# A change to a kernel

A Trainium2 kernel in Tile for eight cores. Each change is traced through the code before it is run; then its result is given, and at the end why.

## The inputs

From the reference program:

~~~python
kernel_name = 'mk_conv_seq_d2_conv_nchw512_956cf8'
~~~

The reference program's inputs, by name, type and shape, before any split over the cores:

~~~text
x: bfloat16 [8, 512, 32, 32]
L0_conv_Wq: bfloat16 [512, 512]
L0_conv_bq: bfloat16 [512]
L0_conv_Wk: bfloat16 [512, 512]
L0_conv_bk: bfloat16 [512]
L0_conv_Wv: bfloat16 [512, 512]
L0_conv_bv: bfloat16 [512]
L0_conv_Wo: bfloat16 [512, 512]
L0_conv_bo: bfloat16 [512]
L0_conv_gamma: bfloat16 [512]
L0_conv_beta: bfloat16 [512]
L1_conv_gamma: bfloat16 [512]
L1_conv_beta: bfloat16 [512]
L1_conv_wq: bfloat16 [512, 512]
L1_conv_bq: bfloat16 [512]
L1_conv_wk: bfloat16 [512, 512]
L1_conv_bk: bfloat16 [512]
L1_conv_wv: bfloat16 [512, 512]
L1_conv_bv: bfloat16 [512]
L1_conv_wp: bfloat16 [512, 512]
L1_conv_bp: bfloat16 [512]
~~~

## The kernel

This version passes the check below.

~~~python
from concourse import bass, mybir
from concourse.kernels.custom_comms.mesh import tile_mesh_allgather_device
from concourse.masks import make_identity
from concourse.replica_groups import get_dma_mask_from_physical, logical_to_physical_core_id
BF = mybir.dt.bfloat16
F32 = mybir.dt.float32
AF = mybir.ActivationFunctionType
ALU = mybir.AluOpType
ENG = mybir.EngineType
AX = mybir.AxisListType
P = 128
C = 512
N = 1024
CC = 4
NH = 8
HD = 64
EPS = 1e-5
SAFE = 64.0
GS = 2
GROUPS = [list(range(8))]
BLOCKS = [(0, 256), (256, 256), (512, 256), (768, 256)]
PIECES = [(0, 0, 4), (1, 0, 4), (2, 0, 2), (2, 2, 4), (3, 0, 1), (3, 1, 2), (3, 2, 3), (3, 3, 4)]
def input_shard_spec():
    return {"x": (("core_a", "core_b", "hbm"), None, None, None)}
def kernel(tc, ins, outs):
    nc = tc.nc
    out_v = outs[0].rearrange("r (a p) h w -> p (r a) (h w)", p=P)
    out_r = outs[0].rearrange("r (a p) h w -> p r a (h w)", p=P)
    x_v = ins["x"][0].rearrange("(a p) h w -> p a (h w)", p=P)
    def nat(name):
        return ins[name].rearrange("(a p) c -> p a c", p=P)
    with (
        tc.sbuf_pool(name="keep", bufs=1) as keep,
        tc.sbuf_pool(name="small", bufs=4) as small,
        tc.psum_pool(name="pss", bufs=3) as pss,
        tc.psum_pool(name="psm", bufs=2) as psm,
        tc.manual_schedule(engines={ENG.PE, ENG.Activation}),
    ):
        def s_tile():
            return pss.tile([P, 2, 512], F32, name="s")
        def m_tile(shape, dt=F32):
            return psm.tile(shape, dt, name="m", tag="m")
        xs = keep.tile([P, CC, N], BF, name="xs")
        qT = [keep.tile([P, N], BF, name=f"qT{p}") for p in range(4)]
        kT = [keep.tile([P, N], BF, name=f"kT{p}") for p in range(4)]
        V = keep.tile([P, 8, NH, HD + 1], BF, name="V")
        WoT = keep.tile([P, CC, C], BF, name="WoT")
        MT = keep.tile([P, CC, C], BF, name="MT")
        WpT = keep.tile([P, CC, C], BF, name="WpT")
        x1 = keep.tile([P, CC, N], BF, name="x1")
        cols = keep.tile([P, 40], F32, name="cols")
        colsb = keep.tile([P, 40], BF, name="colsb")
        idn = keep.tile([P, P], BF, name="idn")
        onesc = keep.tile([P, P], BF, name="onesc")
        ones = keep.tile([P, P], BF, name="ones")
        gmat = keep.tile([P, P], F32, name="gmat")
        nhalf = keep.tile([P, CC], F32, name="nhalf")
        hmat = keep.tile([P, P], F32, name="hmat")
        onesf = keep.tile([P, P], F32, name="onesf")
        idnf = keep.tile([P, P], F32, name="idnf")
        okc = keep.tile([P, 4], F32, name="okc")
        bq2 = keep.tile([P, CC], F32, name="bq2")
        bv2 = keep.tile([P, CC], F32, name="bv2")
        bv2b = keep.tile([P, CC], BF, name="bv2b")
        bo2 = keep.tile([P, CC], F32, name="bo2")
        u1 = keep.tile([P, CC], F32, name="u1")
        bp2 = keep.tile([P, CC], F32, name="bp2")
        A1 = keep.tile([P, CC], F32, name="A1")
        B1 = keep.tile([P, CC], F32, name="B1")
        VEC = ["L0_conv_gamma", "L0_conv_beta", "L0_conv_bq", "L0_conv_bv", "L0_conv_bo", "L1_conv_gamma", "L1_conv_beta", "L1_conv_bq", "L1_conv_bv", "L1_conv_bp"]
        ix = {n: i * 4 for i, n in enumerate(VEC)}
        def col(name, a):
            return cols[:, ix[name] + a: ix[name] + a + 1]
        def colb(name, a):
            return colsb[:, ix[name] + a: ix[name] + a + 1]
        def gn_affine(pool, gps):
            gam = cols[:, ix["L1_conv_gamma"]:ix["L1_conv_gamma"] + 4].unsqueeze(2)
            bet = cols[:, ix["L1_conv_beta"]:ix["L1_conv_beta"] + 4].unsqueeze(2)
            gs = pool.tile([P, CC, 2], F32, name="gs")
            nc.vector.tensor_copy(gs[:], gps[:])
            gv = pool.tile([P, CC, 1], F32, name="gv")
            m3 = pool.tile([P, CC, 1], F32, name="m3")
            nc.vector.tensor_tensor(m3[:], gs[:, :, 0:1], gs[:, :, 0:1], ALU.mult)
            nc.vector.scalar_tensor_tensor(gv[:], gs[:, :, 1:2], EPS, m3[:], op0=ALU.add, op1=ALU.subtract)
            nc.gpsimd.tensor_tensor(gv[:], gv[:], nhalf[:].unsqueeze(2), ALU.pow)
            nc.vector.scalar_tensor_tensor(m3[:], gs[:, :, 0:1], -1.0, gam, op0=ALU.mult, op1=ALU.mult)
            nc.vector.tensor_tensor(A1[:].unsqueeze(2), gv[:], gam, ALU.mult)
            nc.vector.tensor_tensor(m3[:], m3[:], gv[:], ALU.mult)
            nc.vector.tensor_tensor(B1[:].unsqueeze(2), m3[:], bet, ALU.add)
        with tc.sbuf_pool(name="l0", bufs=1) as l0, tc.sbuf_pool(name="ptp", bufs=4) as ptp:
            WqT = l0.tile([P, CC, C], BF, name="WqT")
            WkT = l0.tile([P, CC, C], BF, name="WkT")
            WvT = l0.tile([P, CC, C], BF, name="WvT")
            wv1 = l0.tile([P, CC, C], BF, name="wv1")
            wp1T = l0.tile([P, CC, C], BF, name="wp1T")
            wq1 = l0.tile([P, CC, C], BF, name="wq1")
            wk1 = l0.tile([P, CC, C], BF, name="wk1")
            xn = l0.tile([P, CC, N], BF, name="xn")
            o_sb = [l0.tile([P, 8, P], BF, name=f"o{p}") for p in range(4)]
            oT = [l0.tile([P, N], BF, name=f"oT{p}") for p in range(4)]
            vta = l0.tile([12, P], BF, name="vta")
            vtb = l0.tile([28, P], BF, name="vtb")
            def vec_load(i):
                t, j = (vta, i) if i < 3 else (vtb, i - 3)
                nc.sync.dma_start(out=t[4 * j:4 * j + 4, :], in_=ins[VEC[i]].rearrange("(a p) -> a p", p=P))
            for c in range(CC):
                nc.sync.dma_start(out=xs[:, c, :], in_=x_v[:, c, :])
            for i in range(3):
                vec_load(i)
            nc.sync.dma_start(out=wq1[:], in_=nat("L1_conv_wq"))
            nc.sync.dma_start(out=wk1[:], in_=nat("L1_conv_wk"))
            nc.sync.dma_start_transpose(out=WqT[:], in_=ins["L0_conv_Wq"][:, :])
            nc.sync.dma_start_transpose(out=WkT[:], in_=ins["L0_conv_Wk"][:, :])
            nc.sync.dma_start_transpose(out=WvT[:], in_=ins["L0_conv_Wv"][:, :])
            for i in range(3, len(VEC)):
                vec_load(i)
            nc.sync.dma_start_transpose(out=WoT[:], in_=ins["L0_conv_Wo"][:, :])
            nc.sync.dma_start_transpose(out=wp1T[:], in_=ins["L1_conv_wp"][:, :])
            nc.sync.dma_start(out=wv1[:], in_=nat("L1_conv_wv"))
            nc.vector.memset(onesc[:], 1.0 / C)
            warm = l0.tile([P, 512], BF, name="warm")
            nc.vector.memset(warm[:], 0.0)
            nc.vector.memset(ones[:], 1.0)
            nc.vector.memset(nhalf[:], -0.5)
            epst = l0.tile([P, 1], F32, name="epst")
            nc.vector.memset(epst[:], EPS)
            lnw = l0.tile([P, 1], F32, name="lnw")
            nc.scalar.activation(lnw[:], epst[:], AF.Ln)
            def warm_pe(k):
                w = s_tile()
                for i in range(k):
                    nc.tensor.matmul(w[:, i % 2, :], onesc[:], warm[:], start=True, stop=True)
            make_identity(nc, idn[:])
            nc.vector.memset(gmat[:], 1.0 / 16)
            g3 = gmat[:].rearrange("p (g i) -> p g i", i=16)
            nc.gpsimd.affine_select(out=g3, in_=g3, compare_op=ALU.is_ge, fill=0.0, base=0,
                                    pattern=[[-16, 8], [0, 16]], channel_multiplier=1)
            nc.gpsimd.affine_select(out=g3, in_=g3, compare_op=ALU.is_ge, fill=0.0, base=15,
                                    pattern=[[16, 8], [0, 16]], channel_multiplier=-1)
            nc.vector.memset(hmat[:], 0.0)
            nc.vector.memset(onesf[:], 1.0)
            nc.gpsimd.tensor_copy(idnf[:], idn[:])
            for j in range(2):
                nc.vector.memset(hmat[j * HD:(j + 1) * HD, j * HD:(j + 1) * HD], HD ** -0.5)
            nc.vector.memset(V[:, :, :, HD:HD + 1], 1.0)
            sq = l0.tile([P, CC, N], BF, name="sq")
            warm_pe(6)
            mean_ps, ex2_ps = s_tile(), s_tile()
            for c in range(CC):
                nc.vector.tensor_tensor(sq[:, c, :], xs[:, c, :], xs[:, c, :], ALU.mult)
            def stat_mm(ps, src, c):
                for h in range(2):
                    nc.tensor.matmul(ps[:, h, :], onesc[:], src[:, c, h * 512:(h + 1) * 512],
                                     start=(c == 0), stop=(c == CC - 1))
            for ps, src, c in ((mean_ps, xs, 0), (ex2_ps, sq, 0), (mean_ps, xs, 1), (mean_ps, xs, 2), (ex2_ps, sq, 1),
                               (mean_ps, xs, 3), (ex2_ps, sq, 2), (ex2_ps, sq, 3)):
                stat_mm(ps, src, c)
            def vec_cols(t, o, n):
                m = m_tile([P, n], BF)
                nc.tensor.transpose(m[:], t[:], idn[0:n, 0:n])
                nc.vector.tensor_copy(cols[:, o:o + n], m[:])
                nc.vector.tensor_copy(colsb[:, o:o + n], m[:])
            vec_cols(vta, 0, 12)
            warm_pe(6)
            mean = l0.tile([P, N], BF, name="mean")
            msq = l0.tile([P, 2, 512], F32, name="msq")
            var = [l0.tile([P, 512], F32, name=f"var{h}") for h in range(2)]
            rstd = [l0.tile([P, 512], BF, name=f"rstd{h}") for h in range(2)]
            for h in range(2):
                nc.scalar.activation(msq[:, h, :], mean_ps[:, h, :], AF.Square)
            for h in range(2):
                nc.scalar.copy(mean[:, h * 512:(h + 1) * 512], mean_ps[:, h, :])
            for h in range(2):
                nc.vector.scalar_tensor_tensor(var[h][:], ex2_ps[:, h, :], 0.0, msq[:, h, :],
                                               op0=ALU.max, op1=ALU.subtract)
                nc.vector.tensor_scalar(var[h][:], var[h][:], 0.0, None, op0=ALU.max)
            for h in range(2):
                nc.scalar.activation(var[h][:], var[h][:], AF.Ln, bias=epst[:])
            for h in range(2):
                nc.scalar.activation(rstd[h][:], var[h][:], AF.Exp, scale=-0.5)
            for h in range(2):
                sl = slice(h * 512, (h + 1) * 512)
                for c in range(CC):
                    (nc.vector, nc.gpsimd)[h].tensor_tensor(xn[:, c, sl], xs[:, c, sl], mean[:, sl], ALU.subtract)
                    nc.vector.tensor_scalar(xn[:, c, sl], xn[:, c, sl], col("L0_conv_gamma", c), None, op0=ALU.mult)
                for c in range(CC):
                    nc.vector.tensor_tensor(xn[:, c, sl], xn[:, c, sl], rstd[h][:], ALU.mult)
            gm = {}
            kS = sq
            def qk_quantum(p, which, h):
                w, dst = ((WqT, qT), (WkT, kT))[which]
                m = m_tile([P, 512])
                for c in range(CC):
                    nc.tensor.matmul(m[:], w[:, c, p * P:(p + 1) * P], xn[:, c, h * 512:(h + 1) * 512],
                                     start=(c == 0), stop=(c == CC - 1))
                if p == 0 and which == 0:
                    nc.scalar.activation(dst[p][:, h * 512:(h + 1) * 512], m[:], AF.Identity, bias=bq2[:, p:p + 1])
                elif p == 0:
                    nc.scalar.copy(dst[p][:, h * 512:(h + 1) * 512], m[:])
                elif which == 0:
                    nc.vector.tensor_scalar(dst[p][:, h * 512:(h + 1) * 512], m[:], bq2[:, p:p + 1], None, op0=ALU.add)
                else:
                    nc.vector.tensor_copy(dst[p][:, h * 512:(h + 1) * 512], m[:])
                if h == 0:
                    gm[p, which] = small.tile([P, 2], F32, name=f"gm{which}")
                nc.vector.tensor_reduce(gm[p, which][:, h:h + 1], dst[p][:, h * 512:(h + 1) * 512], axis=AX.X,
                                        op=ALU.max, apply_absolute_value=True)
            def guard(p):
                gq, gk = gm[p, 0], gm[p, 1]
                mq = small.tile([P, 1], F32, name="mq")
                nc.vector.tensor_tensor(mq[:], gq[:, 0:1], gq[:, 1:2], ALU.max)
                prod = small.tile([P, 1], F32, name="prod")
                nc.vector.tensor_scalar(prod[:], gk[:, 0:1], gk[:, 1:2], mq[:], op0=ALU.max, op1=ALU.mult)
                m = m_tile([P, 1])
                nc.tensor.matmul(m[:], hmat[:], prod[:], start=True, stop=True)
                nc.vector.tensor_scalar(okc[:, p:p + 1], m[:], SAFE, None, op0=ALU.is_le)
                for h in range(2):
                    nc.vector.tensor_scalar(kS[:, p, h * 512:(h + 1) * 512], kT[p][:, h * 512:(h + 1) * 512],
                                            okc[:, p:p + 1], None, op0=ALU.mult)
            def v_quantum(nt):
                m = m_tile([P, 512])
                for c in range(CC):
                    nc.tensor.matmul(m[:], xn[:, c, nt * P:(nt + 1) * P], WvT[:, c, :],
                                     start=(c == 0), stop=(c == CC - 1))
                nc.vector.tensor_copy(V[:, nt, :, 0:HD], m[:].rearrange("p (h d) -> p h d", d=HD))
            PT = {}
            def s_unit_mm(p, h, kt):
                s = s_tile()
                for j in range(2):
                    nc.tensor.matmul(s[:, j, :], kS[j * HD:(j + 1) * HD, p, kt * P:(kt + 1) * P],
                                     qT[p][j * HD:(j + 1) * HD, h * 512:(h + 1) * 512], start=True, stop=True)
                return s
            def s_unit_exp(s, p, h, kt):
                if (p, h) not in PT:
                    PT[p, h] = ptp.tile([P, 8, 2, 512], BF, name="PT")
                nc.scalar.activation(PT[p, h][:, kt, :, :], s[:], AF.Exp, scale=HD ** -0.5)
            def pv_quantum(p, h, j):
                m = m_tile([P, 4, HD + 1])
                for qt in range(4):
                    for kt in range(8):
                        nc.tensor.matmul(m[:, qt, :], PT[p, h][:, kt, j, qt * P:(qt + 1) * P],
                                         V[:, kt, 2 * p + j, :], start=(kt == 0), stop=(kt == 7))
                rd = small.tile([P, 4, 1], F32, name="rd")
                nc.vector.reciprocal(rd[:], m[:, :, HD:HD + 1])
                nc.vector.tensor_tensor(o_sb[p][:, h * 4:(h + 1) * 4, j * HD:(j + 1) * HD], m[:, :, 0:HD],
                                        rd[:].to_broadcast([P, 4, HD]), ALU.mult)
            def t_quantum(p, h):
                m = m_tile([P, 4, P], BF)
                for qt in range(4):
                    nc.tensor.transpose(m[:, qt, :], o_sb[p][:, h * 4 + qt, :], idn[:])
                nc.vector.tensor_copy(oT[p][:, h * 512:(h + 1) * 512], m[:].rearrange("p a b -> p (a b)"))
            def fold2(dst, lhs, rhs, c0):
                m = s_tile()
                for i in range(2):
                    c = c0 + i
                    for a in range(CC):
                        nc.tensor.matmul(m[:, i, :], lhs[:, a, c * P:(c + 1) * P], rhs[:, a, :],
                                         start=(a == 0), stop=(a == CC - 1))
                nc.scalar.copy(dst[:, c0:c0 + 2, :], m[:])
            def bias_fold(dst, w, vec, add):
                m = m_tile([P, CC])
                for oc in range(CC):
                    for a in range(CC):
                        nc.tensor.matmul(m[:, oc:oc + 1], w[:, a, oc * P:(oc + 1) * P],
                                         vec[:, a:a + 1] if isinstance(vec, bass.AP) else colb(vec, a),
                                         start=(a == 0), stop=(a == CC - 1))
                if add is None:
                    nc.vector.tensor_copy(dst[:], m[:])
                else:
                    nc.vector.tensor_tensor(dst[:], m[:], cols[:, ix[add]:ix[add] + 4], ALU.add)
            def qk_fill(p):
                return [lambda p=p, w=w, h=h: qk_quantum(p, w, h) for h in range(2) for w in range(2)]
            def v_fill(lo, hi):
                return [lambda nt=nt: v_quantum(nt) for nt in range(lo, hi)]
            def pv_fill(p, h):
                return [lambda p=p, h=h, j=j: pv_quantum(p, h, j) for j in range(2)]
            def t_fill(p, h):
                return [lambda p=p, h=h: t_quantum(p, h)]
            fold2(MT, wq1, wk1, 0)
            bias_fold(bq2, WqT, "L0_conv_beta", "L0_conv_bq")
            qk_quantum(0, 0, 0)
            qk_quantum(0, 1, 0)
            v_quantum(0)
            qk_quantum(0, 1, 1)
            qk_quantum(0, 0, 1)
            for nt in range(1, 4):
                v_quantum(nt)
            guard(0)
            v_quantum(4)
            fills = []
            def at(pos, f):
                fills.append((pos, f))
            def gd(p):
                return lambda: guard(p)
            f = qk_fill(1)
            v = v_fill(5, 8)
            c = pv_fill(0, 0)
            for pos, q in ((2, v[0]), (4, f[0]), (4, f[1]), (6, f[2]), (8, f[3]), (8, v[1]), (10, v[2]), (12, c[0]),
                           (12, gd(1)), (14, c[1]), (16, lambda: vec_cols(vtb, 12, 28))):
                at(pos, q)
            for p in (1, 2):
                f, b_, c = qk_fill(p + 1), pv_fill(p - 1, 1), pv_fill(p, 0)
                for pos, q in ((2, t_fill(p - 1, 0)[0]), (2, f[0]), (4, b_[0]), (4, f[1]), (6, f[2]), (8, f[3]), (8, b_[1]),
                               (10, c[0]), (12, t_fill(p - 1, 1)[0]), (12, gd(p + 1)), (14 if p == 1 else 18, c[1])):
                    at(16 * p + pos, q)
            bfold = [lambda: (bias_fold(bv2, WvT, "L0_conv_beta", "L0_conv_bv"),
                              nc.vector.tensor_copy(bv2b[:], bv2[:])),
                     lambda: bias_fold(bo2, WoT, bv2b[:], "L0_conv_bo")]
            wo0 = [lambda oc=oc: wo_quantum(oc, 0) for oc in range(CC)]
            b_, c = pv_fill(2, 1), pv_fill(3, 0)
            for pos, q in ((52, b_[0]), (52, t_fill(2, 0)[0]), (54, b_[1]), (56, bfold[0]), (56, t_fill(2, 1)[0]),
                           (58, c[0]), (58, bfold[1]), (60, c[1]), (62, t_fill(3, 0)[0]), (62, wo0[0]),
                           (64, wo0[1]), (64, wo0[2]), (64, wo0[3])):
                at(pos, q)
            stats = l0.tile([P, CC, 2, 6], F32, name="stats")
            def wo_quantum(oc, h):
                m = m_tile([P, 512])
                for p in range(4):
                    nc.tensor.matmul(m[:], WoT[:, p, oc * P:(oc + 1) * P], oT[p][:, h * 512:(h + 1) * 512],
                                     start=(p == 0), stop=(p == 3))
                sl = slice(h * 512, (h + 1) * 512)
                nc.vector.scalar_tensor_tensor(x1[:, oc, sl], m[:], bo2[:, oc:oc + 1], xs[:, oc, sl],
                                               op0=ALU.add, op1=ALU.add)
                nc.vector.bn_stats(stats[:, oc, h, :], x1[:, oc, sl])
            units = [(p, h, kt) for p in range(4) for h in range(2) for kt in range(8)]
            done = 0
            for g in range(0, 64, GS):
                grp = units[g:g + GS]
                ss = [s_unit_mm(*u) for u in grp]
                for sg, u in zip(ss, grp):
                    s_unit_exp(sg, *u)
                while done < len(fills) and fills[done][0] <= min(g + GS, 64):
                    fills[done][1]()
                    done += 1
            assert done == len(fills)
            for j in range(2):
                pv_quantum(3, 1, j)
            fold2(MT, wq1, wk1, 2)
            t_quantum(3, 1)
            for oc in range(CC):
                wo_quantum(oc, 1)
            mv = l0.tile([P, CC, 2], F32, name="mv")
            for oc in range(CC):
                nc.vector.bn_aggr(mv[:, oc, :], stats[:, oc, :, :])
            m2 = l0.tile([P, CC, 1], F32, name="m2")
            nc.vector.tensor_tensor(m2[:], mv[:, :, 0:1], mv[:, :, 0:1], ALU.mult)
            nc.vector.tensor_tensor(mv[:, :, 1:2], mv[:, :, 1:2], m2[:], ALU.add)
            fold2(WpT, wv1, wp1T, 0)
            gps = m_tile([P, CC, 2])
            nc.tensor.matmul(gps[:].rearrange("p a b -> p (a b)"), gmat[:], mv[:].rearrange("p a b -> p (a b)"),
                             start=True, stop=True)
            fold2(WpT, wv1, wp1T, 2)
            bias_fold(u1, wk1, "L1_conv_bq", None)
            bias_fold(bp2, wp1T, "L1_conv_bv", "L1_conv_bp")
            gn_affine(l0, gps)
        with (
            tc.sbuf_pool(name="l1", bufs=1, reuse_waits="tile") as l1,
            tc.sbuf_pool(name="l1b", bufs=2, reuse_waits="tile") as l1b,
        ):
            h1 = [l1.tile([P, N], BF, name=f"h1_{c}") for c in range(CC)]
            q1 = [l1.tile([P, N], BF, name=f"q1_{c}") for c in range(CC)]
            v1 = l1.tile([P, 8, C], BF, name="v1")
            sc1 = l1.tile([P, 1], F32, name="sc1")
            sq1 = l1.tile([P, 2, CC, N], BF, name="sq1")
            xr = l1.tile([P, CC, N], BF, name="xr")
            P1 = [l1.tile([P, 8, nb], BF, name=f"P1_{b}") for b, (n0, nb) in enumerate(BLOCKS)]
            ob = [l1.tile([P, hi - lo, BLOCKS[b][1]], BF, name=f"ob_{i}") for i, (b, lo, hi) in enumerate(PIECES)]
            gath = [l1.tile([P, 7, hi - lo, BLOCKS[b][1]], BF, name=f"ga_{i}") for i, (b, lo, hi) in enumerate(PIECES)]
            def make_h1():
                for h in range(2):
                    sl = slice(h * 512, (h + 1) * 512)
                    for c in range(CC):
                        if c % 2 == 0:
                            nc.vector.tensor_scalar(h1[c][:, sl], x1[:, c, sl], A1[:, c:c + 1], B1[:, c:c + 1],
                                                    op0=ALU.mult, op1=ALU.add)
                        else:
                            nc.scalar.activation(h1[c][:, sl], x1[:, c, sl], AF.Identity,
                                                 scale=A1[:, c:c + 1], bias=B1[:, c:c + 1])
            make_h1()
            def q1_quantum(oc, h):
                m = m_tile([P, 512])
                for c in range(CC):
                    nc.tensor.matmul(m[:], MT[:, c, oc * P:(oc + 1) * P], h1[c][:, h * 512:(h + 1) * 512],
                                     start=(c == 0), stop=(c == CC - 1))
                nc.vector.tensor_scalar(q1[oc][:, h * 512:(h + 1) * 512], m[:], u1[:, oc:oc + 1], None, op0=ALU.add)
            def v1_quantum(nt):
                m = m_tile([P, 512])
                for c in range(CC):
                    nc.tensor.matmul(m[:], h1[c][:, nt * P:(nt + 1) * P], WpT[:, c, :],
                                     start=(c == 0), stop=(c == CC - 1))
                nc.scalar.copy(v1[:, nt, :], m[:])
            def make_q1():
                for h in range(2):
                    for oc in range(CC):
                        q1_quantum(oc, h)
                for c in range(CC):
                    nc.vector.tensor_scalar(xr[:, c, :], x1[:, c, :], bp2[:, c:c + 1], None, op0=ALU.add)
            make_q1()
            def s1_unit(b, u):
                n0, nb = BLOCKS[b]
                per = 512 // nb
                s = s_tile()
                for i in range(2 * per):
                    mt = u * 2 * per + i
                    for c in range(CC):
                        nc.tensor.matmul(s[:, i // per, (i % per) * nb:(i % per + 1) * nb],
                                         h1[c][:, mt * P:(mt + 1) * P], q1[c][:, n0:n0 + nb],
                                         start=(c == 0), stop=(c == CC - 1))
                nc.scalar.activation(
                    P1[b][:, u * 2 * per:(u + 1) * 2 * per, :].rearrange("p a n -> p (a n)"),
                    s[:].rearrange("p a n -> p (a n)"), AF.Exp, scale=sc1[:])
            rds = {}
            def den1(b):
                n0, nb = BLOCKS[b]
                d = m_tile([P, nb])
                if b < nblk - 1:
                    t4 = l1b.tile([P, 4, nb], BF, name="t4")
                    nc.vector.tensor_tensor(t4[:], P1[b][:, 0:4, :], P1[b][:, 4:8, :], ALU.add)
                    t2 = l1b.tile([P, 2, nb], BF, name="t2")
                    nc.vector.tensor_tensor(t2[:], t4[:, 0:2, :], t4[:, 2:4, :], ALU.add)
                    t1 = l1b.tile([P, 1, nb], BF, name="t1")
                    nc.vector.tensor_tensor(t1[:], t2[:, 0:1, :], t2[:, 1:2, :], ALU.add)
                    nc.tensor.matmul(d[:], ones[:], t1[:, 0, :], start=True, stop=True)
                else:
                    for mt in range(8):
                        nc.tensor.matmul(d[:], ones[:], P1[b][:, mt, :], start=(mt == 0), stop=(mt == 7))
                rds[b] = l1b.tile([P, nb], F32, name="rden")
                nc.vector.reciprocal(rds[b][:], d[:])
            def pv1(b, oc, npo):
                n0, nb = BLOCKS[b]
                m = m_tile([P, npo, nb])
                for i in range(npo):
                    for mt in range(8):
                        nc.tensor.matmul(m[:, i, :], v1[:, mt, (oc + i) * P:(oc + i + 1) * P], P1[b][:, mt, :],
                                         start=(mt == 0), stop=(mt == 7))
                t = l1b.tile([P, npo, nb], BF, name="t")
                nc.vector.tensor_tensor(t[:], m[:], rds[b][:].unsqueeze(1).to_broadcast([P, npo, nb]), ALU.mult)
                i, lo = next((i, lo) for i, (pb, lo, hi) in enumerate(PIECES) if pb == b and lo <= oc < hi)
                nc.vector.tensor_tensor(ob[i][:, oc - lo:oc - lo + npo, :], t[:], xr[:, oc:oc + npo, n0:n0 + nb], ALU.add)
            nblk = len(BLOCKS)
            nu = [8 * nb // 1024 for _, nb in BLOCKS]
            for i, src in enumerate((h1, q1)):
                for c in range(CC):
                    nc.scalar.activation(sq1[:, i, c, :], src[c][:], AF.Square)
            for nt in range(4):
                v1_quantum(nt)
            nrm = m_tile([P, 2, 8])
            for i in range(2):
                for nt in range(8):
                    for c in range(CC):
                        nc.tensor.matmul(nrm[:, i, nt:nt + 1], sq1[:, i, c, nt * P:(nt + 1) * P], ones[:, 0:1],
                                         start=(c == 0), stop=(c == CC - 1))
            nmax = l1.tile([P, 2], F32, name="nmax")
            nc.vector.tensor_reduce(nmax[:], nrm[:], axis=AX.X, op=ALU.max)
            gmax = l1.tile([1, 2], F32, name="gmax")
            v1_quantum(4)
            ntr = m_tile([1, 2, P])
            for i in range(2):
                nc.tensor.transpose(ntr[:, i, :], nmax[:, i:i + 1], idnf[:])
            okps = m_tile([1, 4])
            nc.tensor.matmul(okps[:], onesf[:, 0:1], okc[:], start=True, stop=True)
            nc.vector.tensor_reduce(gmax[:], ntr[:], axis=AX.X, op=ALU.max)
            okall = l1.tile([1, 5], F32, name="okall")
            nc.vector.tensor_scalar(gmax[:], gmax[:], 1e15, None, op0=ALU.min)
            nc.vector.tensor_scalar(gmax[:, 0:1], gmax[:, 0:1], gmax[:, 1:2], None, op0=ALU.mult)
            nc.vector.tensor_scalar(okall[:, 4:5], gmax[:, 0:1], SAFE * SAFE * C, None, op0=ALU.is_le)
            for nt in range(5, 7):
                v1_quantum(nt)
            okb = m_tile([P, 1])
            nc.tensor.matmul(okb[:], onesf[0:1, :], okall[:, 4:5], start=True, stop=True)
            nc.vector.tensor_scalar(sc1[:], okb[:], C ** -0.5, None, op0=ALU.mult)
            v1_quantum(7)
            nc.vector.tensor_scalar(okall[:, 0:4], okps[:], P - 0.5, None, op0=ALU.is_ge)
            okm = l1.tile([1, 1], F32, name="okm")
            nc.vector.tensor_reduce(okm[:], okall[:], axis=AX.X, op=ALU.min)
            okr = l1.tile([1, 8, 1], F32, name="okr")
            tile_mesh_allgather_device(tc, okr[:], okm[:], "R p f -> S p R f", replica_groups=GROUPS)
            nc.vector.tensor_reduce(okm[:], okr[:].rearrange("p r f -> p (r f)"), axis=AX.X, op=ALU.min)
            oki = l1.tile([1, 1], mybir.dt.int32, name="oki")
            nc.vector.tensor_copy(oki[:], okm[:])
            all_safe = nc.values_load(oki[0:1, 0:1], min_val=0, max_val=1)
            s1_unit(0, 0)
            s1_unit(0, 1)
            for b in range(nblk):
                if b + 1 < nblk:
                    s1_unit(b + 1, 0)
                    den1(b)
                    pv1(b, 0, 2)
                    s1_unit(b + 1, 1)
                    pv1(b, 2, 2)
                else:
                    den1(b)
                    for oc in range(CC):
                        pv1(b, oc, 1)
            with tc.collective(replica_groups=GROUPS, shared_outs=[g[:] for g in gath], sems=len(PIECES)) as cc:
                for arm in tc.SwitchCoreId([ENG.Pool, ENG.SP], n=128):
                    rank = arm.logical % 8
                    base = arm.logical - rank
                    if rank == 0:
                        cc.wait_entry_barrier(synchronizes=[g[:] for g in gath])
                        inc = sum(bin(get_dma_mask_from_physical(logical_to_physical_core_id(base + r), arm.pa.phys)).count("1")
                                  for r in range(1, 8))
                        for i, (b, lo, hi) in enumerate(PIECES):
                            n0, nb = BLOCKS[b]
                            cc.wait_inc(cc.sems[i], inc, acquire=[gath[i][:]])
                            nc.sync.dma_start(out=out_v[:, lo:hi, n0:n0 + nb], in_=ob[i][:])
                            if hi - lo == CC:
                                nc.sync.dma_start(out=out_v[:, 4:32, n0:n0 + nb],
                                                  in_=gath[i][:].rearrange("p r a n -> p (r a) n"))
                            else:
                                for a in range(lo, hi):
                                    nc.sync.dma_start(out=out_r[:, 1:8, a, n0:n0 + nb], in_=gath[i][:, :, a - lo, :])
                    else:
                        dst = logical_to_physical_core_id(base)
                        mask = get_dma_mask_from_physical(arm.pa.phys, dst)
                        for i in range(len(PIECES)):
                            cc.remote_dma(gath[i][:, rank - 1, :, :], ob[i][:], remote_sem=cc.sems[i],
                                          pid=dst % 8, routing_id=arm.pa.rid, dma_engine_mask=mask)
            with tc.If(all_safe == 0):
                with tc.sbuf_pool(name="slow", bufs=2) as sl2:
                    o2 = sq1[:, 0, :, :].rearrange("p a (t d) -> p a t d", d=P)
                    every = sq1[:, 1, :, :].rearrange("p a n -> p (a n)").rearrange("p (r f) -> p r f", r=8)
                    def softmax_T(s, scale):
                        mx = sl2.tile([P, 1], F32, name="mx")
                        nc.vector.tensor_reduce(mx[:], s[:].rearrange("p a n -> p (a n)"), axis=AX.X, op=ALU.max)
                        nc.vector.tensor_scalar(mx[:], mx[:], -scale, None, op0=ALU.mult)
                        e = sl2.tile([P, N], BF, name="e")
                        nc.scalar.activation(e[:], s[:].rearrange("p a n -> p (a n)"), AF.Exp, scale=scale, bias=mx[:])
                        m = m_tile([P, 8, P], BF)
                        for kt in range(8):
                            nc.tensor.transpose(m[:, kt, :], e[:, kt * P:(kt + 1) * P], idn[:])
                        pt = sl2.tile([P, 8, P], BF, name="pt")
                        nc.vector.tensor_copy(pt[:], m[:])
                        return pt
                    for p in range(4):
                        for j in range(2):
                            for qt in range(8):
                                s = s_tile()
                                for h in range(2):
                                    nc.tensor.matmul(s[:, h, :], qT[p][j * HD:(j + 1) * HD, qt * P:(qt + 1) * P],
                                                     kT[p][j * HD:(j + 1) * HD, h * 512:(h + 1) * 512],
                                                     start=True, stop=True)
                                pt = softmax_T(s, HD ** -0.5)
                                m = m_tile([P, HD + 1])
                                for kt in range(8):
                                    nc.tensor.matmul(m[:], pt[:, kt, :], V[:, kt, 2 * p + j, :],
                                                     start=(kt == 0), stop=(kt == 7))
                                rd = sl2.tile([P, 1], F32, name="srd")
                                nc.vector.reciprocal(rd[:], m[:, HD:HD + 1])
                                nc.vector.tensor_scalar(o2[:, p, qt, j * HD:(j + 1) * HD], m[:, 0:HD], rd[:], None,
                                                        op0=ALU.mult)
                    for p in range(4):
                        m = m_tile([P, 8, P], BF)
                        for qt in range(8):
                            nc.tensor.transpose(m[:, qt, :], o2[:, p, qt, :], idn[:])
                        nc.vector.tensor_copy(q1[p][:], m[:].rearrange("p a b -> p (a b)"))
                    st2 = sl2.tile([P, CC, 2, 6], F32, name="st2")
                    mv2 = sl2.tile([P, CC, 2], F32, name="mv2")
                    for oc in range(CC):
                        for h in range(2):
                            sl = slice(h * 512, (h + 1) * 512)
                            m = m_tile([P, 512])
                            for p in range(4):
                                nc.tensor.matmul(m[:], WoT[:, p, oc * P:(oc + 1) * P], q1[p][:, sl],
                                                 start=(p == 0), stop=(p == 3))
                            nc.vector.scalar_tensor_tensor(x1[:, oc, sl], m[:], bo2[:, oc:oc + 1], xs[:, oc, sl],
                                                           op0=ALU.add, op1=ALU.add)
                            nc.vector.bn_stats(st2[:, oc, h, :], x1[:, oc, sl])
                        nc.vector.bn_aggr(mv2[:, oc, :], st2[:, oc, :, :])
                    m4 = sl2.tile([P, CC, 1], F32, name="m4")
                    nc.vector.tensor_tensor(m4[:], mv2[:, :, 0:1], mv2[:, :, 0:1], ALU.mult)
                    nc.vector.tensor_tensor(mv2[:, :, 1:2], mv2[:, :, 1:2], m4[:], ALU.add)
                    gps2 = m_tile([P, CC, 2])
                    nc.tensor.matmul(gps2[:].rearrange("p a b -> p (a b)"), gmat[:],
                                     mv2[:].rearrange("p a b -> p (a b)"), start=True, stop=True)
                    gn_affine(sl2, gps2)
                    make_h1()
                    make_q1()
                    for nt in range(8):
                        v1_quantum(nt)
                    for qt in range(8):
                        qs = slice(qt * P, (qt + 1) * P)
                        s = s_tile()
                        for h in range(2):
                            for c in range(CC):
                                nc.tensor.matmul(s[:, h, :], q1[c][:, qs], h1[c][:, h * 512:(h + 1) * 512],
                                                 start=(c == 0), stop=(c == CC - 1))
                        pt = softmax_T(s, C ** -0.5)
                        d = m_tile([P, P])
                        for mt in range(8):
                            nc.tensor.matmul(d[:], ones[:], pt[:, mt, :], start=(mt == 0), stop=(mt == 7))
                        rd = sl2.tile([P, P], F32, name="srd1")
                        nc.vector.reciprocal(rd[:], d[:])
                        for oc in range(CC):
                            m = m_tile([P, P])
                            for mt in range(8):
                                nc.tensor.matmul(m[:], v1[:, mt, oc * P:(oc + 1) * P], pt[:, mt, :],
                                                 start=(mt == 0), stop=(mt == 7))
                            t = sl2.tile([P, P], BF, name="st")
                            nc.vector.tensor_tensor(t[:], m[:], rd[:], ALU.mult)
                            nc.vector.tensor_tensor(xr[:, oc, qs], t[:], xr[:, oc, qs], ALU.add)
                    for q8 in range(8):
                        qs = slice(q8 * P, (q8 + 1) * P)
                        mine = sl2.tile([P, 512], BF, name="mine")
                        nc.vector.tensor_copy(mine[:].rearrange("p (a n) -> p a n", a=CC), xr[:, :, qs])
                        tile_mesh_allgather_device(tc, every, mine[:], "R p f -> S p R f", replica_groups=GROUPS)
                        nc.sync.dma_start(out=out_v[:, :, qs], in_=every.rearrange("p r (a n) -> p (r a) n", a=CC))
~~~

## The check

Each version is built for the chip and then run in the instruction-level simulator with its race detector on. The run must end, and the outputs must be finite and agree with the reference within bounds. A version can fail by a data race, a semaphore race, a deadlock, NaN or inf, wrong values, a read of memory that it has not written, or a refusal by the build. The simulator fills memory that was never written with NaN and refuses most reads of bytes that still belong to an earlier tile. Tile gives a tile its slot at its first write; tiles of one tag take their slots in the order in which the code first writes them, while other ready work may be reordered; a deadlock over slots is found when the kernel is built.

## Change 1, to the kernel above

~~~diff
--- before.py
+++ after.py
@@ -1,3 +1,4 @@
+from contextlib import ExitStack
 from concourse import bass, mybir
 from concourse.kernels.custom_comms.mesh import tile_mesh_allgather_device
 from concourse.masks import make_identity
@@ -15,7 +16,7 @@
 NH = 8
 HD = 64
 EPS = 1e-5
-SAFE = 64.0
+SAFE = 1.0
 GS = 2
 GROUPS = [list(range(8))]
 BLOCKS = [(0, 256), (256, 256), (512, 256), (768, 256)]
@@ -107,7 +108,7 @@
                 nc.sync.dma_start(out=xs[:, c, :], in_=x_v[:, c, :])
             for i in range(3):
                 vec_load(i)
-            nc.sync.dma_start(out=wq1[:], in_=nat("L1_conv_wq"))
+            nc.sync.dma_start(out=wq1[:, :, 0:256], in_=nat("L1_conv_wq")[:, :, 0:256])
             nc.sync.dma_start(out=wk1[:], in_=nat("L1_conv_wk"))
             nc.sync.dma_start_transpose(out=WqT[:], in_=ins["L0_conv_Wq"][:, :])
             nc.sync.dma_start_transpose(out=WkT[:], in_=ins["L0_conv_Wk"][:, :])
@@ -117,6 +118,7 @@
             nc.sync.dma_start_transpose(out=WoT[:], in_=ins["L0_conv_Wo"][:, :])
             nc.sync.dma_start_transpose(out=wp1T[:], in_=ins["L1_conv_wp"][:, :])
             nc.sync.dma_start(out=wv1[:], in_=nat("L1_conv_wv"))
+            nc.sync.dma_start(out=wq1[:, :, 256:512], in_=nat("L1_conv_wq")[:, :, 256:512])
             nc.vector.memset(onesc[:], 1.0 / C)
             warm = l0.tile([P, 512], BF, name="warm")
             nc.vector.memset(warm[:], 0.0)
@@ -178,13 +180,14 @@
                 nc.scalar.activation(var[h][:], var[h][:], AF.Ln, bias=epst[:])
             for h in range(2):
                 nc.scalar.activation(rstd[h][:], var[h][:], AF.Exp, scale=-0.5)
-            for h in range(2):
+            def normalise(h):
                 sl = slice(h * 512, (h + 1) * 512)
                 for c in range(CC):
                     (nc.vector, nc.gpsimd)[h].tensor_tensor(xn[:, c, sl], xs[:, c, sl], mean[:, sl], ALU.subtract)
                     nc.vector.tensor_scalar(xn[:, c, sl], xn[:, c, sl], col("L0_conv_gamma", c), None, op0=ALU.mult)
                 for c in range(CC):
                     nc.vector.tensor_tensor(xn[:, c, sl], xn[:, c, sl], rstd[h][:], ALU.mult)
+            normalise(0)
             gm = {}
             kS = sq
             def qk_quantum(p, which, h):
@@ -222,7 +225,8 @@
                 for c in range(CC):
                     nc.tensor.matmul(m[:], xn[:, c, nt * P:(nt + 1) * P], WvT[:, c, :],
                                      start=(c == 0), stop=(c == CC - 1))
-                nc.vector.tensor_copy(V[:, nt, :, 0:HD], m[:].rearrange("p (h d) -> p h d", d=HD))
+                (nc.scalar.copy if nt < 5 else nc.vector.tensor_copy)(V[:, nt, :, 0:HD],
+                                                                      m[:].rearrange("p (h d) -> p h d", d=HD))
             PT = {}
             def s_unit_mm(p, h, kt):
                 s = s_tile()
@@ -278,6 +282,7 @@
                 return [lambda p=p, h=h: t_quantum(p, h)]
             fold2(MT, wq1, wk1, 0)
             bias_fold(bq2, WqT, "L0_conv_beta", "L0_conv_bq")
+            normalise(1)
             qk_quantum(0, 0, 0)
             qk_quantum(0, 1, 0)
             v_quantum(0)
@@ -292,25 +297,24 @@
                 fills.append((pos, f))
             def gd(p):
                 return lambda: guard(p)
-            f = qk_fill(1)
-            v = v_fill(5, 8)
-            c = pv_fill(0, 0)
-            for pos, q in ((2, v[0]), (4, f[0]), (4, f[1]), (6, f[2]), (8, f[3]), (8, v[1]), (10, v[2]), (12, c[0]),
-                           (12, gd(1)), (14, c[1]), (16, lambda: vec_cols(vtb, 12, 28))):
-                at(pos, q)
-            for p in (1, 2):
-                f, b_, c = qk_fill(p + 1), pv_fill(p - 1, 1), pv_fill(p, 0)
-                for pos, q in ((2, t_fill(p - 1, 0)[0]), (2, f[0]), (4, b_[0]), (4, f[1]), (6, f[2]), (8, f[3]), (8, b_[1]),
-                               (10, c[0]), (12, t_fill(p - 1, 1)[0]), (12, gd(p + 1)), (14 if p == 1 else 18, c[1])):
-                    at(16 * p + pos, q)
             bfold = [lambda: (bias_fold(bv2, WvT, "L0_conv_beta", "L0_conv_bv"),
                               nc.vector.tensor_copy(bv2b[:], bv2[:])),
                      lambda: bias_fold(bo2, WoT, bv2b[:], "L0_conv_bo")]
             wo0 = [lambda oc=oc: wo_quantum(oc, 0) for oc in range(CC)]
-            b_, c = pv_fill(2, 1), pv_fill(3, 0)
-            for pos, q in ((52, b_[0]), (52, t_fill(2, 0)[0]), (54, b_[1]), (56, bfold[0]), (56, t_fill(2, 1)[0]),
-                           (58, c[0]), (58, bfold[1]), (60, c[1]), (62, t_fill(3, 0)[0]), (62, wo0[0]),
-                           (64, wo0[1]), (64, wo0[2]), (64, wo0[3])):
+            v = v_fill(5, 8)
+            f = [None] + [qk_fill(p) for p in (1, 2, 3)]
+            pv = [[pv_fill(p, h) for h in range(2)] for p in range(4)]
+            t = [[t_fill(p, h)[0] for h in range(2)] for p in range(4)]
+            for pos, q in (
+                    (2, f[1][0]), (4, f[1][1]), (6, f[1][2]), (8, f[1][3]), (10, v[0]), (12, gd(1)), (14, v[1]),
+                    (16, v[2]),
+                    (18, f[2][0]), (20, f[2][1]), (22, pv[0][0][0]), (24, f[2][2]), (24, pv[0][0][1]), (26, f[2][3]),
+                    (28, t[0][0]), (28, pv[0][1][0]), (30, gd(2)), (32, pv[0][1][1]),
+                    (34, f[3][0]), (34, t[0][1]), (36, f[3][1]), (38, pv[1][0][0]), (40, f[3][2]), (40, pv[1][0][1]),
+                    (42, f[3][3]), (44, t[1][0]), (44, pv[1][1][0]), (46, gd(3)), (48, pv[1][1][1]),
+                    (50, pv[2][0][0]), (50, t[1][1]), (52, pv[2][0][1]), (54, pv[2][1][0]), (54, t[2][0]),
+                    (56, pv[2][1][1]), (58, bfold[0]), (58, t[2][1]), (58, pv[3][0][0]), (60, pv[3][0][1]),
+                    (62, bfold[1]), (62, t[3][0]), (62, wo0[0]), (64, wo0[1]), (64, wo0[2]), (64, wo0[3])):
                 at(pos, q)
             stats = l0.tile([P, CC, 2, 6], F32, name="stats")
             def wo_quantum(oc, h):
@@ -356,6 +360,7 @@
         with (
             tc.sbuf_pool(name="l1", bufs=1, reuse_waits="tile") as l1,
             tc.sbuf_pool(name="l1b", bufs=2, reuse_waits="tile") as l1b,
+            ExitStack() as coll,
         ):
             h1 = [l1.tile([P, N], BF, name=f"h1_{c}") for c in range(CC)]
             q1 = [l1.tile([P, N], BF, name=f"q1_{c}") for c in range(CC)]
@@ -388,7 +393,7 @@
                 for c in range(CC):
                     nc.tensor.matmul(m[:], h1[c][:, nt * P:(nt + 1) * P], WpT[:, c, :],
                                      start=(c == 0), stop=(c == CC - 1))
-                nc.scalar.copy(v1[:, nt, :], m[:])
+                (nc.vector.tensor_copy if nt < 3 else nc.scalar.copy)(v1[:, nt, :], m[:])
             def make_q1():
                 for h in range(2):
                     for oc in range(CC):
@@ -439,13 +444,13 @@
                 nc.vector.tensor_tensor(ob[i][:, oc - lo:oc - lo + npo, :], t[:], xr[:, oc:oc + npo, n0:n0 + nb], ALU.add)
             nblk = len(BLOCKS)
             nu = [8 * nb // 1024 for _, nb in BLOCKS]
-            for i, src in enumerate((h1, q1)):
-                for c in range(CC):
-                    nc.scalar.activation(sq1[:, i, c, :], src[c][:], AF.Square)
-            for nt in range(4):
+            for c in range(CC):
+                nc.gpsimd.tensor_tensor(sq1[:, 0, c, :], h1[c][:], h1[c][:], ALU.mult)
+                nc.scalar.activation(sq1[:, 1, c, :], q1[c][:], AF.Square)
+            for nt in range(3):
                 v1_quantum(nt)
             nrm = m_tile([P, 2, 8])
-            for i in range(2):
+            for i in (1, 0):
                 for nt in range(8):
                     for c in range(CC):
                         nc.tensor.matmul(nrm[:, i, nt:nt + 1], sq1[:, i, c, nt * P:(nt + 1) * P], ones[:, 0:1],
@@ -453,34 +458,38 @@
             nmax = l1.tile([P, 2], F32, name="nmax")
             nc.vector.tensor_reduce(nmax[:], nrm[:], axis=AX.X, op=ALU.max)
             gmax = l1.tile([1, 2], F32, name="gmax")
-            v1_quantum(4)
+            okall = l1.tile([1, 5], F32, name="okall")
+            v1_quantum(3)
             ntr = m_tile([1, 2, P])
             for i in range(2):
                 nc.tensor.transpose(ntr[:, i, :], nmax[:, i:i + 1], idnf[:])
+            nc.vector.tensor_reduce(gmax[:], ntr[:], axis=AX.X, op=ALU.max)
             okps = m_tile([1, 4])
             nc.tensor.matmul(okps[:], onesf[:, 0:1], okc[:], start=True, stop=True)
-            nc.vector.tensor_reduce(gmax[:], ntr[:], axis=AX.X, op=ALU.max)
-            okall = l1.tile([1, 5], F32, name="okall")
             nc.vector.tensor_scalar(gmax[:], gmax[:], 1e15, None, op0=ALU.min)
             nc.vector.tensor_scalar(gmax[:, 0:1], gmax[:, 0:1], gmax[:, 1:2], None, op0=ALU.mult)
             nc.vector.tensor_scalar(okall[:, 4:5], gmax[:, 0:1], SAFE * SAFE * C, None, op0=ALU.is_le)
-            for nt in range(5, 7):
-                v1_quantum(nt)
+            nc.vector.tensor_scalar(okall[:, 0:4], okps[:], P - 0.5, None, op0=ALU.is_ge)
+            v1_quantum(4)
             okb = m_tile([P, 1])
             nc.tensor.matmul(okb[:], onesf[0:1, :], okall[:, 4:5], start=True, stop=True)
             nc.vector.tensor_scalar(sc1[:], okb[:], C ** -0.5, None, op0=ALU.mult)
-            v1_quantum(7)
-            nc.vector.tensor_scalar(okall[:, 0:4], okps[:], P - 0.5, None, op0=ALU.is_ge)
+            s1_unit(0, 0)
             okm = l1.tile([1, 1], F32, name="okm")
             nc.vector.tensor_reduce(okm[:], okall[:], axis=AX.X, op=ALU.min)
             okr = l1.tile([1, 8, 1], F32, name="okr")
-            tile_mesh_allgather_device(tc, okr[:], okm[:], "R p f -> S p R f", replica_groups=GROUPS)
+            cc = coll.enter_context(tc.collective(replica_groups=GROUPS, sems=len(PIECES) + 1,
+                                                  shared_outs=[okr[:]] + [g[:] for g in gath]))
+            cc.remote_dma_broadcast_einops(okr[:], okm[:], remote_sem=cc.sems[len(PIECES)], repeat="R p f -> S p R f")
+            cc.wait_inc(cc.sems[len(PIECES)], 16, acquire=[okr[:]])
             nc.vector.tensor_reduce(okm[:], okr[:].rearrange("p r f -> p (r f)"), axis=AX.X, op=ALU.min)
             oki = l1.tile([1, 1], mybir.dt.int32, name="oki")
             nc.vector.tensor_copy(oki[:], okm[:])
             all_safe = nc.values_load(oki[0:1, 0:1], min_val=0, max_val=1)
-            s1_unit(0, 0)
+            v1_quantum(5)
             s1_unit(0, 1)
+            v1_quantum(6)
+            v1_quantum(7)
             for b in range(nblk):
                 if b + 1 < nblk:
                     s1_unit(b + 1, 0)
@@ -492,30 +501,29 @@
                     den1(b)
                     for oc in range(CC):
                         pv1(b, oc, 1)
-            with tc.collective(replica_groups=GROUPS, shared_outs=[g[:] for g in gath], sems=len(PIECES)) as cc:
-                for arm in tc.SwitchCoreId([ENG.Pool, ENG.SP], n=128):
-                    rank = arm.logical % 8
-                    base = arm.logical - rank
-                    if rank == 0:
-                        cc.wait_entry_barrier(synchronizes=[g[:] for g in gath])
-                        inc = sum(bin(get_dma_mask_from_physical(logical_to_physical_core_id(base + r), arm.pa.phys)).count("1")
-                                  for r in range(1, 8))
-                        for i, (b, lo, hi) in enumerate(PIECES):
-                            n0, nb = BLOCKS[b]
-                            cc.wait_inc(cc.sems[i], inc, acquire=[gath[i][:]])
-                            nc.sync.dma_start(out=out_v[:, lo:hi, n0:n0 + nb], in_=ob[i][:])
-                            if hi - lo == CC:
-                                nc.sync.dma_start(out=out_v[:, 4:32, n0:n0 + nb],
-                                                  in_=gath[i][:].rearrange("p r a n -> p (r a) n"))
-                            else:
-                                for a in range(lo, hi):
-                                    nc.sync.dma_start(out=out_r[:, 1:8, a, n0:n0 + nb], in_=gath[i][:, :, a - lo, :])
-                    else:
-                        dst = logical_to_physical_core_id(base)
-                        mask = get_dma_mask_from_physical(arm.pa.phys, dst)
-                        for i in range(len(PIECES)):
-                            cc.remote_dma(gath[i][:, rank - 1, :, :], ob[i][:], remote_sem=cc.sems[i],
-                                          pid=dst % 8, routing_id=arm.pa.rid, dma_engine_mask=mask)
+            for arm in tc.SwitchCoreId([ENG.Pool, ENG.SP], n=128):
+                rank = arm.logical % 8
+                base = arm.logical - rank
+                if rank == 0:
+                    inc = sum(bin(get_dma_mask_from_physical(logical_to_physical_core_id(base + r), arm.pa.phys)).count("1")
+                              for r in range(1, 8))
+                    for i, (b, lo, hi) in enumerate(PIECES):
+                        n0, nb = BLOCKS[b]
+                        cc.wait_inc(cc.sems[i], inc, acquire=[gath[i][:]])
+                        nc.sync.dma_start(out=out_v[:, lo:hi, n0:n0 + nb], in_=ob[i][:])
+                        if hi - lo == CC:
+                            nc.sync.dma_start(out=out_v[:, 4:32, n0:n0 + nb],
+                                              in_=gath[i][:].rearrange("p r a n -> p (r a) n"))
+                        else:
+                            for a in range(lo, hi):
+                                nc.sync.dma_start(out=out_r[:, 1:8, a, n0:n0 + nb], in_=gath[i][:, :, a - lo, :])
+                else:
+                    dst = logical_to_physical_core_id(base)
+                    mask = get_dma_mask_from_physical(arm.pa.phys, dst)
+                    for i in range(len(PIECES)):
+                        cc.remote_dma(gath[i][:, rank - 1, :, :], ob[i][:], remote_sem=cc.sems[i],
+                                      pid=dst % 8, routing_id=arm.pa.rid, dma_engine_mask=mask)
+            coll.close()
             with tc.If(all_safe == 0):
                 with tc.sbuf_pool(name="slow", bufs=2) as sl2:
                     o2 = sq1[:, 0, :, :].rearrange("p a (t d) -> p a t d", d=P)
~~~

### Trace

1. The hunks, in order.
- Import of `ExitStack`; `SAFE` goes from 64.0 to 1.0 (used in `guard` and in the layer-1 test).
- The `wq1` load is split into columns 0:256 and 256:512, the second half at the end of the sync queue's loads.
- The normalise loop becomes `normalise(h)`. `normalise(0)` is called in place, and `normalise(1)` after `fold2(MT, wq1, wk1, 0)` and `bias_fold(bq2, ...)`.
- `v_quantum` evacuates on ScalarE for nt < 5.
- The `fills` list is rewritten (tag `m`, tag `s`, `PT`, `cols`).
- `v1_quantum` evacuates on VectorE for nt < 3. The squares of `h1` move to GpSimd, and the `nrm` order becomes (1, 0).
- `okps`, `okall`, `okb` and `s1_unit(0, 0)` are reordered.
- The flag allgather joins the one collective, with `sems=len(PIECES) + 1`. The explicit `wait_entry_barrier` goes, and `coll.close()` comes before the If.

2. `wq1`: does `fold2(MT, wq1, wk1, 0)` read an unloaded half? It reads `lhs[:, a, c * P:(c + 1) * P]` with c = 0, 1, so columns 0:256, which the first DMA writes. `fold2(MT, wq1, wk1, 2)` reads 256:512, written by the second DMA. Tile orders both. Closed.

3. `normalise(1)`: is `xn` columns 512:1024 read too early? `qk_quantum(0, 0, 0)`, the first reader of `xn`, is traced after the call. `fold2` and `bias_fold(bq2, ...)` read `wq1`, `wk1`, `WqT`, `cols` and `colsb`. The columns `L0_conv_beta` (4:8) and `L0_conv_bq` (8:12) come from `vec_cols(vta, 0, 12)`, which is still in place. Closed.

4. `v_quantum` on ScalarE: PSUM fp32 read, bf16 SBUF write, both legal for ScalarE. V's column 64 is memset separately and is disjoint from 0:64. Closed.

5. The fill list, compared item by item. Old entries up to position 16: `v[0..2]`, `f[0..3]`, `c[0]`, `gd(1)`, `c[1]` and `(16, lambda: vec_cols(vtb, 12, 28))`. New entries: 2 to 8 `f[1][0..3]`; 10 `v[0]`; 12 `gd(1)`; 14 `v[1]`; 16 `v[2]`; 18 to 26 `f[2]`; then the `pv` and `t` items of pairs 0 to 2, `f[3]`, `gd(2)`, `gd(3)`; last, `bfold`, pair 3 and `wo0`.
Every `qk_fill`, `guard`, `v_fill(5, 8)` and `pv`/`t` for (0..2, both h) and (3, 0) appears. No new entry calls `vec_cols(vtb, 12, 28)`.

6. Is `vec_cols(vtb, ...)` called anywhere else? The function is defined before `vec_cols(vta, 0, 12)`, and that call is the only remaining one. No added diff line has `vtb`. The DMAs still fill `vtb[0:28]`, but nothing transposes it into `cols`. Other writers of `cols` or `colsb`: none, since `vec_cols` holds the only two copies into them. So `cols[:, 12:40]` and `colsb[:, 12:40]` are never written.

7. The first reader of those bytes. `ix` gives `L0_conv_bv` = 12, `L0_conv_bo` = 16, `L1_conv_gamma` = 20, `L1_conv_beta` = 24, `L1_conv_bq` = 28, `L1_conv_bv` = 32 and `L1_conv_bp` = 36. At position 58, `bfold[0]` runs `bias_fold(bv2, WvT, "L0_conv_beta", "L0_conv_bv")`. Its matmuls read `colb` 4:8, which is good; then `nc.vector.tensor_tensor(dst[:], m[:], cols[:, ix[add]:ix[add] + 4], ALU.add)` reads `cols[:, 12:16]`.
`cols` has its slot from its write of 0:12 and sits in the outermost `keep` pool, opened first, so no earlier printed tile owned those bytes. They hold the simulator's NaN fill, not stale data.
Finite plus NaN is NaN in `bv2`. `bv2b` carries it into the matmuls of `bias_fold(bo2, WoT, bv2b[:], "L0_conv_bo")`, which adds `cols[:, 16:20]`, also NaN. `wo_quantum` adds `bo2` to every column of `x1`, so all of `x1`, `stats` and `A1` become NaN. This holds on every schedule.

8. Could `SAFE` or the slow path hide this? The slow path also adds `bo2`, and `gn_affine` reads `cols` 20:28, so both branches see NaN. No escape.

9. Slots of tag `m` (two) in the new layer-1 order. `nrm` takes one and `v1_quantum(3)` the other. `ntr` needs `nrm`'s, freed by the `nmax` reduce. `okps` needs v1(3)'s, freed by its ScalarE copy. `v1_quantum(4)` needs `ntr`'s, freed by the `gmax` reduce. `okb` needs `okps`'s, freed by the `okall[:, 0:4]` op. Each of those needs nothing later on PE, so there is no cycle.
On ScalarE, v1(4)'s copy precedes the Exp of `s1_unit(0, 0)`, whose `sc1` comes from `okb`. No cycle there either.

10. GpSimd squares: `h1` and `sq1` are both in SBUF, so the Trainium skill's PSUM ban on GpSimd is not touched. `sq1[:, 0]` and `sq1[:, 1]` are disjoint, and each is complete before its `nrm` matmuls by Tile's tracking.

11. The collective. The broadcast raises `cc.sems[8]`, and `wait_inc(..., 16, acquire=[okr[:]])` expects 16; pieces use sems 0..7. `okr` joins `shared_outs`. How the entry barrier is placed once the explicit `wait_entry_barrier` is gone lies in builder code that is not printed, so no verdict rests on it. These waits come after the position-58 fill in program order.

12. Weighing. The certain fault is the dropped `vec_cols(vtb, 12, 28)`. The root is a read of unwritten columns; those bytes belong to no earlier tile, so the simulator's refusal does not apply, and the fill is expected to show as NaN at `bv2`, before any remote traffic. The main alternative label is the unwritten read itself (G). The barrier question is only a possibility and lies behind it. The forecast is a failure by NaN.

Verdict before the run: it produces NaN or inf (chance of passing: 3 in 100).

### Result

The version read memory that it had not written, or went out of bounds.

~~~text
concourse.bass_interp.WorkerFailure: Worker process crashed during simulation: 1 (exit code 1), 2 (exit code 1), 3 (exit code 1), 4 (exit code 1), 5 (exit code 1), 6 (exit code 1), 7 (exit code 1), 8 (exit code 1)
Worker 1 raised RuntimeError: Attempt to read data for sbuf tensor cols_122 (id: 20) accessed memory that's uninitialized
(The other workers' errors are in this exception's `raised`, and on stderr.)
~~~

## Trying a fix

Steps 6 and 7 found this fault: the uninitialized read of `cols_122` (id 20), reported by worker 1, is the tile `cols`, whose columns 12:40 lost their only writer, `vec_cols(vtb, 12, 28)`. The simulator refuses that read before any NaN can spread. Position 16 precedes `bfold[0]`.

~~~diff
--- before.py
+++ after.py
@@ -308,5 +308,5 @@
             for pos, q in (
                     (2, f[1][0]), (4, f[1][1]), (6, f[1][2]), (8, f[1][3]), (10, v[0]), (12, gd(1)), (14, v[1]),
-                    (16, v[2]),
+                    (16, v[2]), (16, lambda: vec_cols(vtb, 12, 28)),
                     (18, f[2][0]), (20, f[2][1]), (22, pv[0][0][0]), (24, f[2][2]), (24, pv[0][0][1]), (26, f[2][3]),
                     (28, t[0][0]), (28, pv[0][1][0]), (30, gd(2)), (32, pv[0][1][1]),
~~~

The restored entry writes columns 12:40 of `cols` and `colsb` before position 58, the first reader. It keeps the list sorted, so `done` still reaches `len(fills)`. It takes one `m` slot, freed by two VectorE copies that need nothing later on PE, and adds no SBUF. The first fault may hide another in the merged collective, or in the slow branch if `SAFE = 1.0` now selects it. Neither shows a definite fault in the printed lines, so a pass is likely. Chance of passing: 80 in 100.

The patched version passed the check.

The run confirms that the restored entry cures the fault: columns 12:40 hold the real vectors before position 58. The patched version was not run on a chip. All of change 1 stays, and nothing is given up apart from one `m` slot at position 16. Any later fill entry position before `bfold[0]` would serve as well. The run does not tell which side of `all_safe == 0` was taken, and proves no hunk alone.

## Why change 1 failed

The rule that decides the case is the check's own: a version can fail by a read of memory that it has not written, whether or not the value would later show as NaN. Before the change, the entry `(16, lambda: vec_cols(vtb, 12, 28))` wrote columns 12:40 of `cols` and `colsb`, far ahead of `bfold[0]`.

The message prints no columns, so `cols[:, 12:16]` as the exact read is likely; the other reads of `cols` from column 12 on need later PE results.

The fault is not only the simulator's (not run on a chip): a chip would use whatever bytes lay there as `L0_conv_bv`, `L0_conv_bo` and the layer-1 gamma, beta and biases, so wrong outputs are to be expected.

The trace in hindsight. The forecast was right about the cause and, very likely, the failing read, but not about the form: it expected NaN, and the simulator refused the read. Steps 5 to 7 decided it, by comparing the fill entries and following `cols[:, 12:16]`.

Step 12 is false where it says "the simulator's refusal does not apply" and expects NaN at `bv2`. It considered only bytes of an earlier tile, and the simulator also refuses most reads of bytes never written. The NaN that steps 7 and 8 follow through `bv2`, `x1` and both branches was never computed in the run, as execution ended at the read.

Step 11 left the entry barrier open because builder code is not printed. The patched version keeps that collective and passes, which settles it for the simulator only. The patched version also keeps `SAFE = 1.0`, which no step tested by numbers, and its pass does not show whether the slow branch ran.

To carry over. When a schedule list is rewritten, match every old entry with a new one, single calls such as the transpose of the bias vectors included. For each missing entry, find who else writes what it wrote before the first reader.
